# A change to a kernel

A Trainium2 kernel in raw Bass. Each change is traced through the code before it is run; then its result is given, and at the end why.

## The inputs

From the reference program:

~~~python
kernel_name = 'mk_hybrid_d1_jaxref_r8_6d8276'
~~~

The reference program's inputs, by name, type and shape:

~~~text
L0_attn_a_x: float32 [4, 1024, 256]
L0_attn_a_W_rvk: float32 [768, 256]
L0_attn_a_W_out: float32 [256, 256]
L0_attn_a_time_decay: float32 [256]
L0_attn_a_time_first: float32 [256]
L0_attn_b_wq: float32 [256, 256]
L0_attn_b_bq: float32 [256]
L0_attn_b_wk: float32 [256, 256]
L0_attn_b_bk: float32 [256]
L0_attn_b_wv: float32 [256, 256]
L0_attn_b_bv: float32 [256]
L0_attn_b_wg: float32 [256, 256]
L0_attn_b_bg: float32 [256]
L0_attn_b_wo: float32 [256, 256]
L0_attn_b_bo: float32 [256]
L0_attn_b_gn_w: float32 [256]
L0_attn_b_gn_b: float32 [256]
L0_attn_b_gamma: float32 [16]
L0_ffn_router_w: float32 [256, 64]
L0_ffn_router_bias: float32 [64]
L0_ffn_wg: float32 [64, 256, 64]
L0_ffn_wu: float32 [64, 256, 64]
L0_ffn_wd: float32 [64, 64, 256]
L0_ffn_swg: float32 [2, 256, 256]
L0_ffn_swu: float32 [2, 256, 256]
L0_ffn_swd: float32 [2, 256, 256]
~~~

## The kernel

This version passes the check below. Parts that the changes do not touch are left out, as marked.

~~~python
from contextlib import ExitStack
import concourse.bass as bass
from concourse import mybir
P = 128
F32 = mybir.dt.float32
BF16 = mybir.dt.bfloat16
I32 = mybir.dt.int32
U32 = mybir.dt.uint32
ALU = mybir.AluOpType
ACT = mybir.ActivationFunctionType
AX_X = mybir.AxisListType.X
EPS = 1e-5
class Arena:
    def __init__(self, tensor, floats):
        self.tensor, self.floats, self.at = tensor, floats, 0
    def take(self, *shape, at=None):
        n = 1
        for s in shape:
            n *= s
        start = self.at if at is None else at
        assert start + n <= self.floats, (start, n, self.floats)
        if at is None:
            self.at += n
        piece = self.tensor[:, start:start + n]
        if len(shape) == 2:
            piece = piece.rearrange("p (a b) -> p a b", a=shape[0])
        if len(shape) == 3:
            piece = piece.rearrange("p (a b c) -> p a b c", a=shape[0], b=shape[1])
        if len(shape) == 4:
            piece = piece.rearrange("p (a b c d) -> p a b c d", a=shape[0], b=shape[1], c=shape[2])
        return piece
class Sems:
    def __init__(self, nc, ctx, phase):
        self.nc, self.phase, self.known = nc, phase, {}
        ctx.callback(self.release)
    def __call__(self, name):
        if name not in self.known:
            self.known[name] = self.nc.alloc_semaphore(name=f"{self.phase}_{name}")
# ... lines 39 to 42 left out
class Chain:
    def __init__(self, engine, sem, per_turn=0, turn=0, before=0):
        self.engine, self.sem, self.n = engine, sem, 0
        self.base = per_turn * turn + before
    def step(self, instruction):
        self.n += 1
        instruction.then_inc(self.sem, 1)
    def settled(self):
        self.engine.wait_ge(self.sem, self.base + self.n)
    def link(self, instruction):
        self.step(instruction)
        self.settled()
# ... lines 55 to 58 left out
def time_mix(nc, k, x, w_rvk, w_out, time_decay, time_first):
    B, T, C = x.shape
    TB = T // P
    CH = C // P
    N = 512
    BLK = N // P
    HALVES = B * T // N
    UNITS = HALVES * CH
    RING = 4
    R_MIN = 36.0
    assert T == 2 * N and CH == 2 and BLK == 4 and 2 * C == N
    arena = k.arena
    arena.at = 0
# ... lines 72 to 82 left out
    xn = arena.take(2, BLK, C)
# ... lines 84 to 88 left out
    wa = arena.take(RING, N)
    wb = arena.take(RING, N)
    a2 = arena.take(RING, N)
    b2 = arena.take(RING, N)
    er = arena.take(RING, N)
    vs = arena.take(RING, N)
# ... lines 95 to 100 stand in the diff
    with ExitStack() as ctx:
        sem = Sems(nc, ctx, "mix")
        rkv = [[ctx.enter_context(nc.psum_tensor(f"mix_{g}{c}", [P, N], F32)) for g in "kvr"] for c in range(2)]
        banks = [ctx.enter_context(nc.psum_tensor(f"mix_{g}", [P, N], F32)) for g in ("tp", "op")]
        block = ctx.enter_context(nc.Block())
        @block.sync
        def _(sp):
            for g in range(HALVES):
                sp.dma_start(k.res[:, BLK * g:BLK * (g + 1), :], xv[g]).then_inc(sem(f"x{g}"), 16)
# ... lines 110 to 116 stand in the diff
                .then_inc(sem("tm"), 16)
            act.dma_start(first, time_first.rearrange("(h p) -> p h", p=P), allow_slow_non_contiguous=True)\
# ... lines 119 to 122 left out
            steps = Chain(act, sem("exp_steps"))
            act.wait_ge(sem("leads"), 1)
            def copy_transposes(g):
                for c in range(CH):
                    act.wait_ge(sem("tp_full"), CH * g + c + 1)
                    act.activation(xnt[:, g % 2, c, :], banks[c][:, :], ACT.Copy).then_inc(sem("tp_read"), 1)
            def exps(n):
                c, i = place(n)[2], n % RING
                _, pv, pr = rkv[n % 2]
# ... lines 132 to 137 left out
                act.sem_inc(sem("rkv_free"), 1)
# ... lines 139 to 163 left out
        def _(pe):
# ... lines 165 to 176 left out
            def project(n):
# ... lines 178 to 181 left out
                for which, bank in zip((2, 1, 0), rkv[n % 2]):
                    at = which * C + c * P
# ... lines 184 to 187 left out
            def output(g):
                pe.wait_ge(sem("y_ready"), CH * (g + 1))
                for i, bank in enumerate(banks):
# ... lines 191 to 193 left out
                    for j in range(2):
                        at = (2 * i + j) * P
# ... lines 196 to 212 left out
        def _(pool):
# ... lines 214 to 239 left out
        def _(dve):
# ... lines 241 to 247 left out
            steps = Chain(dve, sem("steps"))
# ... lines 249 to 256 left out
            def statistics(g):
                dve.wait_ge(sem(f"x{g}"), 16)
                for j in range(BLK):
                    steps.step(dve.bn_stats(stats[:, g, j, :], k.res[:, BLK * g + j, :]))
                steps.settled()
                for j in range(BLK):
                    steps.step(dve.bn_aggr(moments[:, g, j, :], stats[:, g, j, :]))
                steps.settled()
                dve.tensor_scalar(rstd[:, g], moments[:, g, :, 1], EPS, None, ALU.add).then_inc(sem("var_ready"), 1)
            def normalise(g):
# ... lines 267 to 269 left out
                for j in range(BLK):
                    dve.tensor_scalar(xn[:, g % 2, j, :], k.res[:, BLK * g + j, :], moments[:, g, j, 0:1],
                                      rstd[:, g, j:j + 1], ALU.subtract, ALU.mult).then_inc(sem("xn_ready"), 1)
            def differences(n):
                _, h, c = place(n)
# ... lines 275 to 279 left out
                dve.scalar_tensor_tensor(delta[:, n % RING, :], pk[:, :], decay[:, c:c + 1], o[:, c, before],
                                         ALU.add, ALU.subtract).then_inc(sem("delta_ready"), 1)
            def states(n):
# ... lines 283 to 288 left out
                dve.wait_ge(sem("steps"), steps.n - 1)
                steps.link(dve.tensor_tensor_scan(p[:, b % 2, c, after], a2[:, i, :], bv2, p[:, b % 2, c, start],
                                                  ALU.mult, ALU.add))
                dve.sem_inc(sem("pq_ready"), 1)
# ... lines 293 to 296 left out
            def add_output(g):
                for j in range(2):
                    dve.wait_ge(sem("op_full"), 2 * g + j + 1)
                    tiles = k.res[:, BLK * g + 2 * j:BLK * g + 2 * j + 2, :]
# ... lines 301 to 309 left out
            for n in range(UNITS + 3):
# ... lines 311 to 319 left out
                    add_output((n - 4) // 2)
                if 2 <= n < UNITS + 2:
# ... lines 322 to 350 stand in the diff
                weight = k.gate[:, bass.ds(2 * pair + j, 1), i:i + 1].rearrange("p o i -> p (o i)")
                dve.scalar_tensor_tensor(tile, self.ring[:, place + j, i, :], weight, tile, ALU.mult, ALU.add)\
                    .then_inc(self.sem("added"), 1)
    def settled(self, dve, pairs):
        dve.wait_ge(self.sem("added"), 2 * self.K * pairs)
def experts(nc, k, phase, turn, router_w, router_bias, w_gu, w_d, sw_gu, sw_d, out=None):
    NT, D = k.res.shape[1], k.res.shape[2]
    E = router_w.shape[1]
    F = w_d.shape[1]
    K = 4
    KH = D // P
    BLK = 4
    N = BLK * P
    NB = NT // BLK
# ... lines 365 to 374 stand in the diff
    hot = [arena.take(BLK * K * E // 2).bitcast(BF16).rearrange("p (t e) -> p t e", e=E) for _ in range(LRING)]
    chosen = arena.take(BLK * E // 2).bitcast(BF16)
    biased = arena.take(BLK, E)
    logit = [arena.take(BLK, E) for _ in range(LRING)]
    place = arena.take(BLK, E)
# ... lines 380 to 384 left out
    wd = arena.take(E, D, at=0)
    arena.at = E * D
    wgu = arena.take(KH, E, 2 * F)
    slot, gate = k.slot, k.gate
# ... lines 389 to 392 left out
    rows = arena.take(2, E).bitcast(I32)
# ... lines 394 to 409 left out
    rw = arena.take(KH, E)
    bias = arena.take(BLK, E)
    stats = arena.take(BLK, 6)
    moments = arena.take(NB, BLK, 2)
    rstd = arena.take(NB, BLK)
# ... lines 415 to 433 stand in the diff
    AHEAD = 2
    LANDED = 16 * BLK * K
    WD_LOADS = NB + 3
    with ExitStack() as ctx:
        sem = Sems(nc, ctx, phase + "_route")
# ... lines 439 to 444 left out
        block = ctx.enter_context(nc.Block())
        @block.sync
        def _(sp):
            sp.dma_start(rw, router_w.rearrange("(h p) n -> p h n", p=P)).then_inc(sem("rw"), 16)
            for j in range(BLK):
                sp.dma_start(bias[:, j, :], router_bias.rearrange("(o e) -> o e", o=1).to_broadcast([P, E]))\
                    .then_inc(sem("rw"), 16)
            sp.dma_start(sgu, sw_gu.rearrange("(h p) n -> p h n", p=P)).then_inc(sem("shared_w"), 16)
            sp.dma_start(sd, sw_d.rearrange("(j p) n -> p j n", p=P)).then_inc(sem("shared_w"), 16)
# ... lines 454 to 460 stand in the diff
                if n == NB - 3:
                    sp.wait_ge(sem("tile_expert"), 1)
                    sp.dma_start(slots.expert.rearrange("(p j) -> p j", j=2), tile_expert_i[0:NX // 2])\
                        .then_inc(sem("expert_out"), 16)
                    sp.wait_ge(sem("expert_out"), 16)
                    sp.dma_start(expert_row[0:1], slots.expert.rearrange("(o n) -> o n", o=1)).then_inc(sem("expert_in"), 16)
# ... lines 467 to 475 stand in the diff
        def _(pe):
            def transposes(n, h):
                pe.wait_ge(sem("xn_done"), BLK * (n + 1))
                if n or h:
                    pe.wait_ge(sem("tp_read"), KH * n + h)
# ... lines 481 to 484 left out
            def logits(n):
                pe.wait_ge(sem("tp_read"), KH * (n + 1))
# ... lines 487 to 505 left out
            def gate_up(n, j):
                q = SH * n + j
                pe.wait_ge(sem("tp_read"), KH * (n + 1))
                if q >= 2:
                    pe.wait_ge(sem("sht_ready"), q - 1)
                for bank, at in ((gate_ps[q % 2], j * P), (up_ps[q % 2], (SH + j) * P)):
                    for h in range(KH):
                        last = pe.matmul(bank[:, :], sgu[:, h, at:at + P], xnt[:, n % TRING, h, :],
                                         start=h == 0, stop=h == KH - 1)
                last.then_inc(sem("gu_full"), 1)
            def down(n, half):
                pe.wait_ge(sem("sht_ready"), SH * (n + 1))
                if n or half:
                    pe.wait_ge(sem("down_read"), 2 * n + half)
                for i in range(2):
                    at = (2 * half + i) * P
                    for m in range(SH):
                        last = pe.matmul(down_ps[:, i, :], sht[:, (SH * n + m) % HRING, at:at + P], sd[:, m, :],
                                         start=m == 0, stop=m == SH - 1)
                last.then_inc(sem("down_full"), 1)
# ... lines 526 to 545 left out
            for n in range(NB):
# ... lines 547 to 559 left out
                down(n, 1)
        @block.scalar
        def _(act):
            act.preload_act_table(ACT.Silu)
# ... lines 564 to 570 stand in the diff
                if n >= TRING:
                    act.wait_ge(sem("gu_full"), SH * (n - TRING + 1))
                    act.wait_ge(sem("lg_full"), n - TRING + 1)
                act.activation(xnt[:, n % TRING, h, :], tp[:, :], ACT.Copy).then_inc(sem("tp_read"), 1)
            def keep_logits(n):
# ... lines 576 to 578 left out
                act.activation(logit[n % LRING], lg[:, :, :], ACT.Copy).then_inc(sem("lg_copied"), 1)
            def silu(n, j):
                q = SH * n + j
                act.wait_ge(sem("gu_full"), q + 1)
                if q >= 2:
                    act.wait_ge(sem("sht_ready"), q - 1)
                act.activation(sg[:, q % 2, :], gate_ps[q % 2][:, :], ACT.Silu).then_inc(sem("sg_ready"), 1)
# ... lines 586 to 615 left out
            act.activation(gate, gate, ACT.Exp).then_inc(sem("gate_exps"), 1)
        @block.gpsimd
        def _(pool):
            pool.iota(tile_no[0:NX // 2], [[P, 2]], base=0, channel_multiplier=2 * P,
                      allow_small_or_imprecise_dtypes=True).then_inc(sem("tables"), 1)
            powers = Chain(pool, sem("power_steps"))
            def power(first, end):
                pool.wait_ge(sem("var_ready"), end)
                powers.link(pool.tensor_tensor(rstd[:, first:end], rstd[:, first:end],
                                               k.minus_half[:, 0:BLK * (end - first)].rearrange("p (n j) -> p n j", j=BLK),
# ... lines 626 to 645 stand in the diff
        @block.vector
        def _(dve):
            steps = Chain(dve, sem("steps"))
            def statistics(n):
                for j in range(BLK):
                    steps.step(dve.bn_stats(stats[:, j, :], k.res[:, BLK * n + j, :]))
                steps.settled()
                for j in range(BLK):
                    steps.step(dve.bn_aggr(moments[:, n, j], stats[:, j, :]))
                steps.settled()
                steps.step(dve.tensor_scalar(rstd[:, n], moments[:, n, :, 1], EPS, None, ALU.add))
                steps.link(dve.tensor_scalar(offset[:, n], moments[:, n, :, 0], -1.0, None, ALU.mult))
                dve.sem_inc(sem("var_ready"), 1)
            def choose(n):
                hots = hot[n % LRING]
                by_choice = hots.rearrange("p (t i) e -> p t i e", i=K)
                sums = chosen.rearrange("p (t e) -> p t e", e=E)
                dve.wait_ge(sem("lg_full"), n + 1)
                steps.link(dve.tensor_tensor(biased, lg[:, :, :], bias, ALU.add))
                dve.sem_inc(sem("lg_biased"), 1)
                for j in range(BLK):
                    steps.step(dve.max(best[:, j, :], biased[:, j, :]))
                steps.settled()
# ... lines 669 to 677 stand in the diff
                dve.sem_inc(sem("chosen_ready"), 1)
            def slots_of(n):
# ... lines 680 to 689 left out
                dve.sem_inc(sem("ranks_read"), 1)
# ... lines 691 to 705 left out
                by_choice = hot[n % LRING].rearrange("p (t i) e -> p t i e", i=K)
# ... lines 707 to 715 left out
                dve.sem_inc(sem("slots_ready"), 1)
# ... lines 717 to 721 left out
            def pick_gates(n):
                by_choice = hot[n % LRING].rearrange("p (t i) e -> p t i e", i=K)
                dve.wait_ge(sem("lg_copied"), n + 1)
                steps.link(dve.tensor_tensor(picked.rearrange("p (t i) e -> p t i e", i=K), by_choice,
                                             logit[n % LRING].unsqueeze(2).to_broadcast([P, BLK, K, E]), ALU.mult))
                steps.link(dve.tensor_reduce(gate[:, BLK * n:BLK * (n + 1), :].rearrange("p t i -> p (t i)"), picked,
                                             AX_X, ALU.add))
                dve.sem_inc(sem("picks_done"), 1)
            def multiply(n, j):
                q = SH * n + j
                dve.wait_ge(sem("sg_ready"), q + 1)
                if q >= HRING:
                    dve.wait_ge(sem("down_full"), 2 * ((q - HRING) // SH + 1))
                dve.tensor_tensor(sht[:, q % HRING, :], sg[:, q % 2, :], up_ps[q % 2][:, :], ALU.mult)\
                    .then_inc(sem("sht_ready"), 1)
            def add_down(n, half):
                dve.wait_ge(sem("down_full"), 2 * n + half + 1)
                tiles = k.res[:, BLK * n + 2 * half:BLK * n + 2 * half + 2, :]
                dve.tensor_tensor(tiles, tiles, down_ps[:, :, :], ALU.add).then_inc(sem("down_read"), 1)
            def name_pages():
# ... lines 742 to 744 left out
                dve.wait_ge(sem("tables"), 1)
# ... lines 746 to 750 left out
                dve.sem_inc(sem("tile_expert"), 1)
            for n in range(5):
                statistics(n)
# ... lines 754 to 767 stand in the diff
                    multiply(n, 1)
                    add_down(n - 1, 1)
                if n + AHEAD < NB:
# ... lines 771 to 778 stand in the diff
                add_down(n, 0)
            add_down(NB - 1, 1)
            steps.link(dve.tensor_reduce(gate_max, gate, AX_X, ALU.max))
            steps.link(dve.tensor_tensor(gate, gate, gate_max.unsqueeze(2).to_broadcast([P, NT, K]), ALU.subtract))
            dve.sem_inc(sem("gates_shifted"), 1)
            dve.wait_ge(sem("gate_exps"), 1)
            steps.link(dve.tensor_reduce(gate_sum, gate, AX_X, ALU.add))
            steps.link(dve.reciprocal(gate_sum, gate_sum))
            steps.link(dve.tensor_tensor(gate, gate, gate_sum.unsqueeze(2).to_broadcast([P, NT, K]), ALU.mult))
    with ExitStack() as ctx:
        sem = Sems(nc, ctx, phase + "_exp")
# ... lines 790 to 798 stand in the diff
            row = expert_row[0:1, 2 * first:2 * (first + RING)]
            _, values = nc.values_load_multi_w_load_instructions(
                row, engines=[engine], min_val=0, max_val=E - 1,
# ... lines 802 to 836 stand in the diff
                pe.wait_ge(sem(f"x_in{n % XRING}"), 16 * (n // XRING + 1))
                if n >= 2:
                    pe.wait_ge(sem("xt_read"), n - 1)
                for j in range(2):
                    for h in range(KH):
# ... lines 842 to 844 left out
            def hidden(n):
                pe.wait_ge(sem("weights_ready"), 2 * (n + 1))
                pe.wait_ge(sem("xt_read"), n + 1)
                if n >= 2:
                    pe.wait_ge(sem("ht_ready"), n - 1)
# ... lines 850 to 884 stand in the diff
                    act.wait_ge(sem("ht_ready"), n - 1)
                act.activation(sig[F:2 * F, n % 2], h_ps[n % 2][0:F, 0:2 * P], ACT.Silu).then_inc(sem("sig_ready"), 1)
# ... lines 887 to 947 stand in the diff
                sp.dma_start(view[:, tiles, :], k.res[:, tiles, :]).then_inc(sem("stored"), 16)
            sp.wait_ge(sem("stored"), 16 * OUTS)
def retention(nc, k, w_qk, w_vg, w_o, b_q, b_k, b_vg, b_o, gn_w, gn_b, gamma, batches):
    B = batches
    NT, D = k.res.shape[1], k.res.shape[2]
    TB = NT // B
    HEADS = gamma.shape[0]
    DH = D // HEADS
# ... lines 956 to 958 left out
    BLK = 4
# ... lines 960 to 964 left out
    arena = k.arena
    arena.at = 0
# ... lines 967 to 981 left out
    xn = arena.take(TB, D)
# ... lines 983 to 997 left out
    update = arena.take(CH, P)
    ret = arena.take(CH, T)
    square = arena.take(CH, T, at=masked_at)
    sums = arena.take(2, CH)
    minus_mean = arena.take(CH)
# ... lines 1003 to 1012 stand in the diff
        pj = [bank(f"pj{i}") for i in range(2)]
# ... lines 1014 to 1034 left out
        block = ctx.enter_context(nc.Block())
        @block.sync
        def _(sp):
            def rows(dst, src, width):
                sp.dma_start(dst, src.rearrange("(o n) -> o n", o=1).to_broadcast([P, width])).then_inc(sem("w"), 16)
# ... lines 1040 to 1058 left out
            W = 2 * P + 1
            for c in range(CH):
                for par in range(2):
                    src = bass.AP(tensor=powers_dram.tensor, offset=(c * HC + par) * W + 1,
                                  ap=[[1, P], [2 * W, GR], [1, P]])
# ... lines 1064 to 1069 stand in the diff
            def transpose_x(b, h, first=False):
                pe.wait_ge(sem("tp_read"), tp_project(b, h, first) + 1)
# ... lines 1072 to 1078 left out
            def project(b, h, uses):
                pe.wait_ge(sem("xnt_ready"), CH * (H * b + h + 1))
                for m in uses:
# ... lines 1082 to 1085 left out
                    if m < PJ_T:
                        weights = wqk[:, :, m * P:(m + 1) * P] if m < 2 * CH else wvg[:, :, D + (m - 2 * CH) * P:][:, :, 0:P]
# ... lines 1088 to 1096 left out
            def chunks(b):
                def output_of(j):
# ... lines 1099 to 1104 left out
                    for c in range(CH):
                        cols = slice(c * P, (c + 1) * P)
# ... lines 1107 to 1118 left out
                for j in range(TB):
                    here = slice(j * P, (j + 1) * P)
# ... lines 1121 to 1124 left out
                    for c in range(CH):
                        for g in range(GR):
                            if c == 0:
                                pe.wait_ge(sem("sc_read"), GR * (TB * b + j) + g + 1)
                            rows = slice(2 * DH * g, 2 * DH * (g + 1))
# ... lines 1130 to 1148 left out
            def output(b):
                for i in range(TB // 2):
# ... lines 1151 to 1153 left out
                    for j in range(2):
                        for c in range(CH):
                            at = (2 * i + j) * P
# ... lines 1157 to 1184 left out
        def _(act):
# ... lines 1186 to 1300 left out
        def _(dve):
# ... lines 1302 to 1305 left out
            def statistics(b, h):
                choices.settled(dve, TB // 2 * b + BLK // 2 * (h + 1))
                steps = Chain(dve, sem("ln_steps"), (2 * BLK + 1) * H, b, (2 * BLK + 1) * h)
                for j in range(BLK):
                    steps.step(dve.bn_stats(stats[:, j, :], one_tile(k.res, TB * b + BLK * h + j)))
                steps.settled()
                dve.sem_inc(sem("stats_complete"), 1)
                for j in range(BLK):
                    steps.step(dve.bn_aggr(moments[:, j, :], stats[:, j, :]))
                steps.settled()
                steps.step(dve.tensor_scalar(rstd, moments[:, :, 1], EPS, None, ALU.add))
                steps.settled()
                dve.sem_inc(sem("var_ready"), 1)
# ... lines 1319 to 1329 left out
            def keep_values(b, h):
                for m in range(PJ_T, PJ_USES):
                    dve.wait_ge(sem("pj_full"), pj_project(b, h) + m + 1)
                    for i in range(2):
                        t = BLK * h + 2 * (m - PJ_T) + i
                        place = values[:, t].rearrange("p g (s d) -> p g s d", d=DH)[:, :, 0:3:2, :]
# ... lines 1336 to 1384 left out
            def gate(b):
# ... lines 1386 to 1395 left out
            def output(b):
                dve.wait_ge(sem("bias_added"), b + 1)
                for i in range(TB // 2):
                    dve.wait_ge(sem("rt_full"), RT_TURN * b + TB + 2 + i + 1)
                    tiles = k.res[:, bass.ds(TB * b + 2 * i, 2), :]
# ... lines 1401 to 1418 left out
            dve.sem_inc(sem("parity"), 1)
# ... lines 1420 to 1429 left out
            dve.sem_inc(sem("sc_read"), GR)
# ... lines 1431 to 1463 left out
class Kept:
    CONSTS = 7
    def __init__(self, nc, ctx):
        def sb(name, shape, dt):
            return ctx.enter_context(nc.sbuf_tensor(name, shape, dt))
        self.nc = nc
        self.ident = sb("ident", [P, P], F32)
        self.gate = sb("gate", [P, 32, 4], F32)[:, :, :]
        self.ones_bf = sb("ones_bf", [P, P], BF16)
        self.tri_bf = sb("tri_bf", [P, P], BF16)
# ... lines 1474 to 1480 stand in the diff
        self.res = sb("residual", [P, 32, 256], F32)
        self.slots = Slots(nc, 32 * P, 256, 64, 4)
# ... lines 1483 to 1502 stand in the diff
        pool.wait_ge(made, self.CONSTS)
        pool.affine_select(out=self.ident[:, :], in_=self.ident[:, :], compare_op=ALU.not_equal, fill=1.0, base=0,
                           pattern=[[-1, P]], channel_multiplier=1).then_inc(self.const_ready, 1)
        pool.affine_select(out=self.tri_bf[:, :], in_=self.tri_bf[:, :], compare_op=ALU.is_gt, fill=0.0, base=0,
                           pattern=[[1, P]], channel_multiplier=-1).then_inc(self.const_ready, 1)
        pool.wait_ge(self.const_ready, 2)
        pool.sem_inc(self.const_ready, self.CONSTS - 2)
# ... lines 1510 to 1517 left out
def kernel(**inputs):
# ... lines 1519 to 1523 left out
    D = g[a + "x"].shape[-1]
# ... lines 1525 to 1556 left out
~~~

## The check

Each version is built for the chip and then run in the instruction-level simulator with its race detector on. The run must end, and the outputs must be finite and agree with the reference within bounds. A version can fail by a data race, a semaphore race, a deadlock, NaN or inf, wrong values, a read of memory that it has not written, or a refusal by the build. The simulator fills memory that was never written with NaN and refuses most reads of bytes that still belong to an earlier tile.

## Change 1, to the kernel above

~~~diff
--- before.py
+++ after.py
@@ -95,6 +95,7 @@
     num = arena.take(RING, N)
     bv2 = arena.take(N)
     yt = arena.take(2, CH, N)
+    assert arena.at <= k.ZERO_AT
     xv = x.rearrange("b (h t p) c -> (b h) p t c", p=P, t=BLK)
     def place(n):
         return n // (2 * CH), n // CH % 2, n % CH
@@ -110,7 +111,7 @@
                 if g == 0:
                     sp.dma_start(wrvk, w_rvk.rearrange("(h p) n -> p h n", p=P)).then_inc(sem("w"), 16)
                     sp.dma_start(wout, w_out.rearrange("(h p) n -> p h n", p=P)).then_inc(sem("w"), 16)
-            k.zero_slots(sp)
+            k.zero_slots(sp, 1, range(k.ZEROINGS))
         @block.scalar
         def _(act):
             act.dma_start(decay, time_decay.rearrange("(h p) -> p h", p=P), allow_slow_non_contiguous=True)\
@@ -322,29 +323,40 @@
                     outputs(n - 2)
             dve.wait_ge(sem("op_read"), 2 * HALVES)
 class Slots:
+    TAIL = 8
+    NOWHERE = 32768
     def __init__(self, nc, tokens, width, experts, choices):
         self.tiles = tokens * choices // P + experts
-        self.width = width
-        self.x = nc.dram_tensor("slots_x", (self.tiles * P, width), F32, kind="Internal").ap()
+        self.pairs = tokens * choices
+        assert self.pairs <= self.NOWHERE
+        self.x = [nc.dram_tensor(f"slots_x{turn}", (self.tiles * P, width + tail), F32, kind="Internal").ap()
+                  for turn, tail in ((1, 0), (2, self.TAIL))]
         self.y = nc.dram_tensor("slots_y", (self.tiles * P, width), F32, kind="Internal").ap()
+        self.y_of = nc.dram_tensor("pairs_y", (self.pairs, width), F32, kind="Internal").ap()
         self.expert = nc.dram_tensor("slots_expert", (self.tiles,), I32, kind="Internal").ap()
 class Choices:
-    def __init__(self, k, sem, ring):
-        self.k, self.sem, self.ring = k, sem, ring
+    def __init__(self, k, sem, ring, transfers):
+        self.k, self.sem, self.ring, self.transfers = k, sem, ring, transfers
         self.G, self.K = ring.shape[1], ring.shape[2]
+    def free(self, engine, t):
+        if t >= self.G:
+            engine.wait_ge(self.sem("added"), 2 * self.K * ((t - self.G) // 2 + 1))
     def gather(self, pool, t):
-        if t >= self.G:
-            pool.wait_ge(self.sem("added"), 2 * self.K * ((t - self.G) // 2 + 1))
+        self.free(pool, t)
         for i in range(self.K):
             pool.indirect_dma_start(out=self.ring[:, t % self.G, i, :], in_=self.k.slots.y, out_offset=None,
                                     in_offset=bass.IndirectOffsetOnAxis(ap=self.k.slot[:, t, i:i + 1], axis=0))\
                 .then_inc(self.sem(f"in{t % self.G}"), 16)
+    def load(self, sp, t):
+        self.free(sp, t)
+        rows = self.k.slots.y_of.rearrange("(t p i) d -> t p i d", p=P, i=self.K)
+        sp.dma_start(self.ring[:, t % self.G], rows[t]).then_inc(self.sem(f"in{t % self.G}"), 16)
     def add_pair(self, dve, pair, turn, place):
         k = self.k
         for i in range(self.K):
             for j in range(2):
                 if i == 0:
-                    dve.wait_ge(self.sem(f"in{place + j}"), 16 * self.K * turn + 16 * self.K)
+                    dve.wait_ge(self.sem(f"in{place + j}"), 16 * self.transfers * turn + 16 * self.transfers)
                 else:
                     dve.wait_ge(self.sem("added"), 2 * self.K * pair + 2 * i + j - 1)
                 tile = one_tile(k.res, 2 * pair + j)
@@ -365,10 +377,13 @@
     SH = sw_d.shape[0] // P
     NX = k.slots.tiles
     slots = k.slots
+    scatters = out is not None
+    x_slots = slots.x[turn - 1]
+    W = x_slots.shape[1]
     arena = k.arena
     arena.at = 0
     TRING, LRING, HRING = 3, 3, SH + 2
-    xn = arena.take(NT, D)
+    xn = arena.take(NT, W)
     XN_END = arena.at
     sgu = arena.take(KH, 2 * SH * P)
     SGU_END = arena.at
@@ -415,19 +430,26 @@
     offset = arena.take(NB, BLK)
     best = arena.take(BLK, 8)
     which = arena.take(BLK, 8).bitcast(U32)
-    choice = arena.take(BLK * K)
+    choices_of = arena.take(BLK, K)
     xnt = arena.take(TRING, KH * N).rearrange("p r (h n) -> p r h n", n=N)
     sg = arena.take(2, N)
     sht = arena.take(HRING, N)
     arena.at = at_experts
-    XRING, YRING, RING = 6, 4, 8
-    xin = arena.take(XRING, 2, D)
-    xt = arena.take(2, 2 * KH * P)
+    XRING, XTRING, YRING, RING = (8, 2, 4, 8) if scatters else (6, 3, 4, 8)
+    xin = arena.take(XRING, 2, W)
+    xt = arena.take(XTRING, 2 * KH * P)
     weights = arena.take(3, 2, KH, 2 * F)
     sig = arena.take(2, 2 * P)
-    ht = arena.take(2, 2 * P)
-    wd_pair = arena.take(2, D)
+    ht = arena.take(3, 2 * P)
+    wd_pair = arena.take(3, D)
     ytile = arena.take(YRING, 2, D)
+    if scatters:
+        every_expert = arena.take(NX).bitcast(I32)
+        hits = arena.take(4, K)
+        target = arena.take(4)
+        goes_to = arena.take(NX).bitcast(I32)
+    else:
+        assert arena.at <= k.ZERO_AT
     arena.at = at_experts
     G = 8
     chosen_y = arena.take(G, K, D)
@@ -454,7 +476,7 @@
             sp.dma_start(wgu, w_gu.rearrange("(h p) e n -> p h e n", p=P)).then_inc(sem("wgu"), 16)
             def load_down(first, end):
                 sp.dma_start(wd[0:F, first:end], w_d[first:end].rearrange("e f d -> f e d")).then_inc(k.wd_in, 16)
-            assert XN_END == NB * BLK * D and SGU_END % D == 0
+            assert XN_END % D == 0 and SGU_END % D == 0
             scratch_end = -(-SCRATCH_END // D)
             load_down(scratch_end, E)
             for n in range(NB):
@@ -467,9 +489,9 @@
                     sp.wait_ge(sem("picks_done"), NB)
                     load_down(SGU_END // D, scratch_end)
                 sp.wait_ge(sem(f"landed{n}"), LANDED)
-                load_down(BLK * n, BLK * (n + 1))
+                load_down(BLK * n * W // D, BLK * (n + 1) * W // D)
             sp.wait_ge(sem("gu_full"), SH * NB)
-            load_down(NT, SGU_END // D)
+            load_down(XN_END // D, SGU_END // D)
             sp.wait_ge(sem("expert_in"), 16)
             sp.wait_ge(sem("wgu"), 16)
         @block.tensor
@@ -564,7 +586,7 @@
             def normalise(n):
                 act.wait_ge(sem("moments_ready"), n + 1)
                 for j in range(BLK):
-                    act.activation(xn[:, BLK * n + j, :], k.res[:, BLK * n + j, :], ACT.Identity,
+                    act.activation(xn[:, BLK * n + j, 0:D], k.res[:, BLK * n + j, :], ACT.Identity,
                                    bias=offset[:, n, j:j + 1], scale=rstd[:, n, j:j + 1]).then_inc(sem("xn_done"), 1)
             def keep_transposes(n, h):
                 act.wait_ge(sem("tp_full"), KH * n + h + 1)
@@ -626,20 +648,24 @@
                                                ALU.pow))
                 pool.tensor_tensor(offset[:, first:end], offset[:, first:end], rstd[:, first:end], ALU.mult)\
                     .then_inc(sem("moments_ready"), end - first)
+            if scatters:
+                pool.iota(xn[:, :, D + K:D + 2 * K], [[K * P, NT], [1, K]], base=-slots.NOWHERE, channel_multiplier=K,
+                          allow_small_or_imprecise_dtypes=True).then_inc(sem("tables"), 1)
             power(0, 1)
             power(1, 2)
             power(2, 6)
-            pool.wait_ge(k.slots_zeroed, 16 * k.ZEROINGS)
+            pool.wait_ge(k.slots_zeroed, 16 * k.ZEROINGS * turn)
+            pool.wait_ge(sem("tables"), 2 if scatters else 1)
             for n in range(NB):
                 pool.wait_ge(sem("xn_done"), BLK * (n + 1))
                 pool.wait_ge(sem("slots_ready"), n + 1)
                 for j in range(BLK):
                     t = BLK * n + j
                     for i in range(K):
-                        pool.indirect_dma_start(out=slots.x, in_=xn[:, t, :], in_offset=None,
+                        pool.indirect_dma_start(out=x_slots, in_=xn[:, t, :], in_offset=None,
                                                 out_offset=bass.IndirectOffsetOnAxis(ap=slot[:, t, i:i + 1], axis=0))\
                             .then_inc(sem(f"landed{n}"), 16)
-                if n == 0:
+                if n == 1:
                     power(6, 8)
             for n in range(NB):
                 pool.wait_ge(sem(f"landed{n}"), LANDED)
@@ -669,9 +695,11 @@
                 for j in range(BLK):
                     steps.step(dve.max_index(which[:, j, :], best[:, j, :], biased[:, j, :]))
                 steps.settled()
-                steps.link(dve.tensor_copy(choice.rearrange("p (t i) -> p t i", i=K), which[:, :, 0:K]))
-                steps.link(dve.tensor_tensor(hots, k.iota64[:, 0:E].unsqueeze(1).to_broadcast([P, BLK * K, E]),
-                                             choice.unsqueeze(2).to_broadcast([P, BLK * K, E]), ALU.is_equal))
+                choice = xn[:, BLK * n:BLK * (n + 1), D:D + K] if scatters else choices_of
+                steps.link(dve.tensor_copy(choice, which[:, :, 0:K]))
+                steps.link(dve.tensor_tensor(by_choice,
+                                             k.iota64[:, 0:E].unsqueeze(1).unsqueeze(1).to_broadcast([P, BLK, K, E]),
+                                             choice.unsqueeze(3).to_broadcast([P, BLK, K, E]), ALU.is_equal))
                 steps.link(dve.tensor_tensor(sums, by_choice[:, :, 0, :], by_choice[:, :, 1, :], ALU.add))
                 for i in range(2, K):
                     steps.link(dve.tensor_tensor(sums, sums, by_choice[:, :, i, :], ALU.add))
@@ -754,14 +782,11 @@
             choose(0)
             statistics(5)
             slots_of(0)
+            multiply(0, 0)
             choose(1)
-            statistics(6)
-            statistics(7)
+            multiply(0, 1)
             slots_of(1)
-            multiply(0, 0)
-            multiply(0, 1)
             pick_gates(0)
-            pick_gates(1)
             for n in range(NB):
                 if n:
                     multiply(n, 0)
@@ -771,8 +796,13 @@
                     choose(n + AHEAD)
                 multiply(n, 2)
                 multiply(n, 3)
+                if n == 0:
+                    statistics(6)
+                    statistics(7)
                 if n + AHEAD < NB:
                     slots_of(n + AHEAD)
+                    if n == 0:
+                        pick_gates(1)
                     pick_gates(n + AHEAD)
                 if n + AHEAD == NB - 1:
                     name_pages()
@@ -790,9 +820,11 @@
         xt_ps, h_ps = [[ctx.enter_context(nc.psum_tensor(f"{phase}_{g}{i}", [P, 512], F32)) for i in range(2)]
                        for g in ("ext", "eh")]
         y_ps = [ctx.enter_context(nc.psum_tensor(f"{phase}_ey{i}", [P, 2, 512], F32)) for i in range(2)]
-        x_v = slots.x.rearrange("(s p t) d -> s p t d", p=P, t=2)
+        x_v = x_slots.rearrange("(s p t) d -> s p t d", p=P, t=2)
         y_v = slots.y.rearrange("(s p t) d -> s p t d", p=P, t=2)
         NP = NX // 2
+        HIDDEN, DOWN = 2, 4
+        Y_LANDED = 32 if scatters else 16
         assert NP % RING == 0
         block = ctx.enter_context(nc.Block())
         def load_experts(engine, held, first):
@@ -802,35 +834,37 @@
                 skip_runtime_bounds_check_because="tile_expert is an index below 64 by its mask")
             for at in range(RING):
                 held[first + at] = values[2 * at:2 * at + 2]
+        def copy_weights(engine, expert, n, j):
+            return engine.tensor_copy(weights[:, n % 3, j], wgu[:, :, bass.ds(expert, 1), :].rearrange("p h o n -> p h (o n)"))
+        def down_of(expert):
+            return wd[0:F, bass.ds(expert, 1), :].rearrange("p o n -> p (o n)")
         @block.sync
         def _(sp):
             def load(n):
                 if n >= XRING:
                     sp.wait_ge(sem("xt_full"), n - XRING + 1)
+                    if scatters:
+                        sp.wait_ge(sem("targets"), (n - XRING) // 2 + 1)
                 sp.dma_start(xin[:, n % XRING], x_v[n]).then_inc(sem(f"x_in{n % XRING}"), 16)
             def store(n):
                 sp.wait_ge(sem("y_kept"), n + 1)
                 sp.dma_start(y_v[n], ytile[:, n % YRING]).then_inc(sem(f"y_out{n % YRING}"), 16)
-            for n in range(XRING - 1):
+            if scatters:
+                sp.dma_start(every_expert, slots.expert.rearrange("(o n) -> o n", o=1).to_broadcast([P, NX]))\
+                    .then_inc(sem("every_expert"), 16)
+            for n in range(XRING):
                 load(n)
-            for n in range(NP):
-                if n + XRING - 1 < NP:
-                    load(n + XRING - 1)
-                store(n)
-            for place in range(YRING):
-                sp.wait_ge(sem(f"y_out{place}"), 16 * NP // YRING)
-        @block.gpsimd
-        def _(pool):
-            held = {}
-            for n in range(NP):
-                if n % RING == 0:
-                    load_experts(mybir.EngineType.Pool, held, n)
-                if n >= 3:
-                    pool.wait_ge(sem("h_full"), n - 2)
-                for j in range(2):
-                    pool.tensor_copy(weights[:, n % 3, j],
-                                     wgu[:, :, bass.ds(held[n][j], 1), :].rearrange("p h o n -> p h (o n)"))\
-                        .then_inc(sem("weights_ready"), 1)
+            if scatters:
+                for n in range(XRING, NP):
+                    load(n)
+            else:
+                for s in range(NP + DOWN):
+                    if s + XRING < NP:
+                        load(s + XRING)
+                    if s >= DOWN:
+                        store(s - DOWN)
+                for place in range(YRING):
+                    sp.wait_ge(sem(f"y_out{place}"), Y_LANDED * NP // YRING)
         @block.tensor
         def _(pe):
             def transposes(n):
@@ -850,35 +884,36 @@
                 for j in range(2):
                     for h in range(KH):
                         last = pe.matmul(h_ps[n % 2][:, j * P:(j + 1) * P], weights[:, n % 3, j, h, :],
-                                         xt[:, n % 2, (j * KH + h) * P:(j * KH + h + 1) * P],
+                                         xt[:, n % XTRING, (j * KH + h) * P:(j * KH + h + 1) * P],
                                          start=h == 0, stop=h == KH - 1)
                 last.then_inc(sem("h_full"), 1)
             def down(n):
                 pe.wait_ge(sem("ht_ready"), n + 1)
-                pe.wait_ge(sem("wd_ready"), n + 1)
+                for j in range(2):
+                    pe.wait_ge(sem(f"wd_ready{j}"), n + 1)
                 if n >= 2:
                     pe.wait_ge(sem("y_kept"), n - 1)
                 for j in range(2):
                     rows = slice(j * F, (j + 1) * F)
-                    last = pe.matmul(y_ps[n % 2][:, j, 0:D], ht[rows, n % 2, j * P:(j + 1) * P],
-                                     wd_pair[rows, n % 2, :], start=True, stop=True)
+                    last = pe.matmul(y_ps[n % 2][:, j, 0:D], ht[rows, n % 3, j * P:(j + 1) * P],
+                                     wd_pair[rows, n % 3, :], start=True, stop=True)
                 last.then_inc(sem("y_full"), 1)
-            for s in range(NP + 3):
+            for s in range(NP + DOWN):
                 if s < NP:
                     transposes(s)
-                if 1 <= s < NP + 1:
-                    hidden(s - 1)
-                if s >= 3:
-                    down(s - 3)
+                if HIDDEN <= s < NP + HIDDEN:
+                    hidden(s - HIDDEN)
+                if s >= DOWN:
+                    down(s - DOWN)
         @block.scalar
         def _(act):
             act.preload_act_table(ACT.Silu)
             held = {}
             def keep_xt(n):
                 act.wait_ge(sem("xt_full"), n + 1)
-                if n >= 2:
-                    act.wait_ge(sem("h_full"), n - 1)
-                act.activation(xt[:, n % 2], xt_ps[n % 2][:, :], ACT.Copy).then_inc(sem("xt_read"), 1)
+                if n >= XTRING:
+                    act.wait_ge(sem("h_full"), n - XTRING + 1)
+                act.activation(xt[:, n % XTRING], xt_ps[n % 2][:, :], ACT.Copy).then_inc(sem("xt_read"), 1)
             def silu(n):
                 act.wait_ge(sem("h_full"), n + 1)
                 if n >= 2:
@@ -887,61 +922,120 @@
             def stage_down(n):
                 if n == 0:
                     act.wait_ge(k.wd_in, 16 * WD_LOADS * turn)
-                if n >= 2:
-                    act.wait_ge(sem("y_full"), n - 1)
-                for j in range(2):
-                    copied = act.activation(wd_pair[j * F:(j + 1) * F, n % 2, :],
-                                            wd[0:F, bass.ds(held[n][j], 1), :].rearrange("p o n -> p (o n)"), ACT.Copy)
-                copied.then_inc(sem("wd_ready"), 1)
-            for s in range(NP + 2):
+                if n % RING == 0:
+                    load_experts(mybir.EngineType.Activation, held, n)
+                if n >= 3:
+                    act.wait_ge(sem("y_full"), n - 2)
+                for j in range(0 if scatters else 1, 2):
+                    act.activation(wd_pair[j * F:(j + 1) * F, n % 3, :], down_of(held[n][j]), ACT.Copy)\
+                        .then_inc(sem(f"wd_ready{j}"), 1)
+            for s in range(NP + HIDDEN):
                 if s < NP:
                     keep_xt(s)
-                if 1 <= s < NP + 1:
-                    silu(s - 1)
-                if s >= 2:
-                    if (s - 2) % RING == 0:
-                        load_experts(mybir.EngineType.Activation, held, s - 2)
-                    stage_down(s - 2)
+                if s >= HIDDEN:
+                    silu(s - HIDDEN)
+                    stage_down(s - HIDDEN)
+        @block.gpsimd
+        def _(pool):
+            if scatters:
+                for n in range(NP):
+                    if n % 2 == 0:
+                        pool.wait_ge(sem("targets"), n // 2 + 1)
+                    pool.wait_ge(sem("y_kept"), n + 1)
+                    for j in range(2):
+                        pool.indirect_dma_start(
+                            out=slots.y_of, in_=ytile[:, n % YRING, j, :], in_offset=None, bounds_check=slots.pairs - 1,
+                            oob_is_err=False, out_offset=bass.IndirectOffsetOnAxis(
+                                ap=goes_to[:, 2 * n + j:2 * n + j + 1], axis=0))\
+                            .then_inc(sem(f"y_out{n % YRING}"), 16)
+                for place in range(YRING):
+                    pool.wait_ge(sem(f"y_out{place}"), Y_LANDED * NP // YRING)
+                return
+            held = {}
+            def gate_up(n):
+                if n % RING == 0:
+                    load_experts(mybir.EngineType.Pool, held, n)
+                if n >= 3:
+                    pool.wait_ge(sem("h_full"), n - 2)
+                for j in range(2):
+                    copy_weights(pool, held[n][j], n, j).then_inc(sem("weights_ready"), 1)
+            def stage_down(n):
+                if n == 0:
+                    pool.wait_ge(k.wd_in, 16 * WD_LOADS * turn)
+                if n >= 3:
+                    pool.wait_ge(sem("y_full"), n - 2)
+                pool.tensor_copy(wd_pair[0:F, n % 3, :], down_of(held[n][0])).then_inc(sem("wd_ready0"), 1)
+            for s in range(NP + HIDDEN):
+                if s < NP:
+                    gate_up(s)
+                if s >= HIDDEN:
+                    stage_down(s - HIDDEN)
         @block.vector
         def _(dve):
+            held = {}
+            steps = Chain(dve, sem("target_steps"))
+            def gate_up(n):
+                if n % RING == 0:
+                    load_experts(mybir.EngineType.DVE, held, n)
+                if n >= 3:
+                    dve.wait_ge(sem("h_full"), n - 2)
+                for j in range(2):
+                    copy_weights(dve, held[n][j], n, j).then_inc(sem("weights_ready"), 1)
+            def find_targets(n):
+                for i in range(2):
+                    dve.wait_ge(sem(f"x_in{(n + i) % XRING}"), 16 * ((n + i) // XRING + 1))
+                tails = xin[:, n % XRING:n % XRING + 2, :, D:].rearrange("p s t d -> p (s t) d")
+                here = every_expert[:, 2 * n:2 * n + 4].unsqueeze(2).to_broadcast([P, 4, K])
+                steps.link(dve.tensor_tensor(hits, tails[:, :, 0:K], here, ALU.is_equal))
+                steps.link(dve.tensor_tensor(hits, hits, tails[:, :, K:2 * K], ALU.mult))
+                steps.link(dve.tensor_reduce(target, hits, AX_X, ALU.add))
+                steps.link(dve.tensor_scalar(goes_to[:, 2 * n:2 * n + 4], target, float(slots.NOWHERE), None, ALU.add))
+                dve.sem_inc(sem("targets"), 1)
             def multiply(n):
                 dve.wait_ge(sem("sig_ready"), n + 1)
-                if n >= 2:
-                    dve.wait_ge(sem("y_full"), n - 1)
+                if n >= 3:
+                    dve.wait_ge(sem("y_full"), n - 2)
                 for j in range(2):
                     cols = slice(j * P, (j + 1) * P)
-                    product = dve.tensor_tensor(ht[j * F:(j + 1) * F, n % 2, cols], sig[F:2 * F, n % 2, cols],
+                    product = dve.tensor_tensor(ht[j * F:(j + 1) * F, n % 3, cols], sig[F:2 * F, n % 2, cols],
                                                 h_ps[n % 2][F:2 * F, cols], ALU.mult)
                 product.then_inc(sem("ht_ready"), 1)
             def keep_y(n):
                 dve.wait_ge(sem("y_full"), n + 1)
                 if n >= YRING:
-                    dve.wait_ge(sem(f"y_out{n % YRING}"), 16 * (n // YRING))
+                    dve.wait_ge(sem(f"y_out{n % YRING}"), Y_LANDED * (n // YRING))
                 dve.tensor_copy(ytile[:, n % YRING], y_ps[n % 2][:, :, 0:D]).then_inc(sem("y_kept"), 1)
-            for s in range(NP + 2):
-                if s < NP:
-                    multiply(s)
-                if s >= 2:
-                    keep_y(s - 2)
+            if scatters:
+                gate_up(0)
+                gate_up(1)
+                dve.wait_ge(sem("every_expert"), 16)
+                find_targets(0)
+            for s in range(HIDDEN, NP + DOWN + 1):
+                if s > DOWN:
+                    keep_y(s - DOWN - 1)
+                if scatters and s < NP:
+                    gate_up(s)
+                    if s % 2:
+                        find_targets(s - 1)
+                if s < NP + HIDDEN:
+                    multiply(s - HIDDEN)
     if out is None:
         return
     with ExitStack() as ctx:
         sem = Sems(nc, ctx, phase + "_sum")
-        choices = Choices(k, sem, chosen_y)
+        choices = Choices(k, sem, chosen_y, 1)
         block = ctx.enter_context(nc.Block())
         @block.vector
         def _(dve):
             with dve.Fori(0, NT // G) as g:
                 for pair in range(G // 2):
                     choices.add_pair(dve, G // 2 * g + pair, g, 2 * pair)
-        @block.gpsimd
-        def _(pool):
-            for t in range(NT):
-                choices.gather(pool, t)
         @block.sync
         def _(sp):
             OUTS = NT // G
             view = out.rearrange("b (t p) c -> p (b t) c", p=P)
+            for t in range(NT):
+                choices.load(sp, t)
             for g in range(OUTS):
                 tiles = slice(g * G, (g + 1) * G)
                 sp.wait_ge(sem("added"), K * G * (g + 1))
@@ -1003,10 +1097,11 @@
     group_scale = arena.take(CH)
     G = 4
     chosen_y = arena.take(G, k.gate.shape[2], D)
+    assert arena.at <= k.ZERO_AT
     powers_dram = nc.dram_tensor("gamma_powers", (HEADS, 2 * P + 1), F32, kind="Internal").ap()
     with ExitStack() as ctx:
         sem = Sems(nc, ctx, "ret")
-        choices = Choices(k, sem, chosen_y)
+        choices = Choices(k, sem, chosen_y, k.gate.shape[2])
         def bank(name):
             return ctx.enter_context(nc.psum_tensor(f"ret_{name}", [P, N], F32))
         tp, rt = bank("tp"), bank("rt")
@@ -1064,6 +1159,11 @@
                     sp.dma_start(turned[:, :, c, par, :], src).then_inc(sem("decay"), 16)
                 src = bass.AP(tensor=powers_dram.tensor, offset=c * HC * W + P + 1, ap=[[W, HC], [0, DH], [1, P]])
                 sp.dma_start(q_decay[:, c, :], src).then_inc(sem("decay"), 16)
+            PAIRS = NT // 2
+            for pair in range(TB // 2, PAIRS):
+                sp.wait_ge(sem("added"), 2 * choices.K * (pair + 1))
+                k.zero_slots(sp, 2, range(k.ZEROINGS * (pair - TB // 2) // (PAIRS - TB // 2),
+                                          k.ZEROINGS * (pair + 1 - TB // 2) // (PAIRS - TB // 2)))
         @block.tensor
         def _(pe):
             pe.wait_ge(sem("w"), 16 * LOADS)
@@ -1474,7 +1574,6 @@
         self.iota64 = sb("iota64", [P, 64], F32)
         self.minus_half = sb("minus_half", [P, 64], F32)
         self.ones_f = sb("ones_f", [P, 64], F32)
-        self.zero = sb("empty_slots", [P, 4 * 256], F32)
         self.const_made = ctx.enter_context(nc.semaphore("const_made"))
         self.const_ready = ctx.enter_context(nc.semaphore("const_ready"))
         self.slot = sb("slot", [P, 32, 4], I32)[:, :, :]
@@ -1483,20 +1582,23 @@
         self.ZEROINGS = self.slots.tiles // 4
         self.wd_in = ctx.enter_context(nc.semaphore("wd_in"))
         self.slots_zeroed = ctx.enter_context(nc.semaphore("slots_zeroed"))
-        floats = 43008
+        floats = 44288
         self.arena = Arena(sb("arena", [P, floats], F32), floats)
-    def zero_slots(self, sp, parts=None):
+        self.ZERO_AT = floats - 4 * (256 + Slots.TAIL)
+        self.zero = self.arena.take(4 * (256 + Slots.TAIL), at=self.ZERO_AT)
+    def zero_slots(self, sp, turn, parts):
         sp.wait_ge(self.const_ready, self.CONSTS)
-        rows = self.slots.x.rearrange("(n p r) d -> n p (r d)", p=P, r=4)
-        for n in range(self.ZEROINGS) if parts is None else parts:
-            sp.dma_start(rows[n], self.zero[:, :]).then_inc(self.slots_zeroed, 16)
+        x = self.slots.x[turn - 1]
+        rows = x.rearrange("(n p r) d -> n p (r d)", p=P, r=4)
+        for n in parts:
+            sp.dma_start(rows[n], self.zero[:, 0:4 * x.shape[1]]).then_inc(self.slots_zeroed, 16)
     def make_constants(self, pool):
         made = self.const_made
         pool.memset(self.ident[:, :], 0.0).then_inc(made, 1)
         pool.memset(self.tri_bf[:, :], 1.0).then_inc(made, 1)
         pool.memset(self.ones_bf[:, :], 1.0).then_inc(made, 1)
         pool.memset(self.minus_half[:, :], -0.5).then_inc(made, 1)
-        pool.memset(self.zero[:, :], 0.0).then_inc(made, 1)
+        pool.memset(self.zero, 0.0).then_inc(made, 1)
         pool.memset(self.ones_f[:, :], 1.0).then_inc(made, 1)
         pool.iota(self.iota64[:, :], [[1, 64]], base=0, channel_multiplier=0,
                   allow_small_or_imprecise_dtypes=True).then_inc(made, 1)
~~~

### Trace

1. Hunks in order.
- time_mix: an assert on `arena.at`; `k.zero_slots(sp, 1, ...)`.
- Slots and Choices: two `slots.x` tensors (256 and 264 wide), new `y_of`, new `load`, and `transfers` in the "in" waits.
- experts, set-up: `xn` is W wide, `choices_of`, ring sizes, `every_expert`, `hits`, `target`, `goes_to`.
- SP route: `load_down` ranges. ACT: `xn[..., 0:D]`.
- Pool route: iota into the `xn` tail, "tables" to 2, `power(6, 8)` after n == 1.
- DVE route: `choice` in `xn`, reordered statistics, multiplies and picks.
- Expert loop: PE lag 2/4, ht and wd_pair rings of 3, `wd_ready0/1`; gate copies on Pool (turn 1) or DVE (turn 2); scatter into `y_of`.
- Sum: SP loads. retention: turn 2 zeroing.
- Kept: `zero` moves into the arena, now 44288 floats.

2. Does SBUF still fit? Bytes per partition: arena 44288·4 = 177152; residual 32768; ident, gate, slot 512 each = 1536; ones_bf, tri_bf, iota64, minus_half, ones_f 256 each = 1280. The sum is 212736. The Trainium skill's SBUF page gives about 208 KiB = 212992 usable. Little remains, and every `sb` call of Kept is printed. It fits narrowly.

3. Do the arena pieces fit? E=64, D=256, F=64: wd and wgu end at 32768. Turn 1 adds 3072+1536+1536+512+768+768+2048 = 10240, giving 43008 against ZERO_AT = 44288−1056 = 43232: 224 floats for pieces before `at_experts`. Turn 2 adds 4224+1024+1536+512+768+768+2048+192+16+4+192 = 11284, giving 44052: 236 left. The lines that place `at_experts` are left out. The limits 224 and 236 look fitted to one another; no printed line breaks them.

4. Is `zero` overwritten while a zeroing reads it? The mix and retention asserts keep them below it. Turn 1 route takes about 9600 floats past `at_experts`, to about 42.6 K; turn 1 experts are asserted. Turn 2 experts do overlap it (44052 > 43232), but Pool's route waits `16 * k.ZEROINGS * turn` = 1536 first, and the expert block follows that route block. Closed by that wait.

5. Are all turn 2 slots zeroed? NT=32; with T=1024, TB=8 and PAIRS=16. Pair 4 does parts 0..4, pair 9 does 20..24, pair 15 does 44..48: 48 transfers. Row views are 4·264 = 1056 wide, equal to the `zero` slice; turn 1 uses 1024. Waits on "added" reach 8·16 = 128, the increments of sixteen pairs.

6. Does wd land on live `xn`? Turn 2 XN_END = 32·264 = 8448 = 33·256, so the assert holds. n=0 loads experts 0..4, floats to 1024 of 1056; n=1 4..8, to 2048 of 2112; n=7 28..33, to 8448. Each end is floored within rows whose landing was awaited. If SH=4 (`multiply(n, 3)` is last), SGU_END = 10496 = 41·256. The load count is 1+1+8+1 = NB+3, still WD_LOADS.

7. Who writes the tail before the scatter reads 264 columns? DVE writes D:D+4 through `tensor_copy(choice, ...)`, before `slots_ready`. Pool's iota writes D+4:D+8 and raises "tables"; Pool waits for 2. The values are t·512 + 4p + i − 32768, all exact in fp32. `name_pages` waits for "tables" ≥ 1; could the second iota meet that alone? Both are Pool instructions, and each core takes its share in order, so all finish the first before all finish the second. The four-dimensional compare has P plus three free dims, as `pick_gates` already had.

8. Can the reordered route deadlock? Power(6,8) now follows scatter 1, and statistics 6 and 7 follow multiply(0,3). Scatter 1 needs `slots_ready` 2, which is before the loop; choose(2) needs only moments from power(2,6). The loop cannot close unless ACT normalises block 6 before silu(0,3). ACT's order is in left-out lines, so this remains open. For multiply(0,0) before choose(1): logits(1) depends on choose(0), not on a later DVE step. Hot slot 0 is rewritten by choose(3), after pick_gates(0); pick_gates(1) and (2) run in trip 0, before it.

9. Turn 2 expert pipeline, DVE: gate_up 0 and 1, targets 0; s=2: gate_up(2), multiply(0); s=5: keep_y(0), gate_up(5), targets(4), multiply(3). PE step 4: transposes(4), hidden(2) needing weights 6 and ht 1, down(0). So keep_y(0) and gate_up(5), which needs `h_full` 3, are both met by PE step 4. In the middle, s=50: keep_y(45) needs down(45), PE step 49, whose hidden(47) needs multiply(45) from DVE step 47. With XTRING=2, keep_xt(n) needs hidden(n−2), PE step n, after transposes(n); that needs multiply(n−4), DVE step n−2. No cycle. Last trip s=100 does keep_y(95).

10. xin reuse: load(n) waits for `xt_full` n−7 and "targets" (n−8)//2+1. targets(s−1) at odd s needs load(s); that needs (s−7)/2 target groups, while (s−1)/2 already exist. Slices `n % 8 : +2` start even, so they end at 8 or below. s=95 produces targets 94, the last.

11. ht and wd_pair, ring of 3: writers wait for `y_full` ≥ n−2, that is down(n−3). h_ps ring of 2: hidden(n) waits for ht_ready n−1. Weights ring: `h_full` n−2. In turn 1, Pool and ACT write different partition halves and PE waits for both `wd_ready` semaphores. Pool at s=8 loads the next sixteen expert values while `held[6][0]` and `held[7][0]` are still to be used; up to 18 values are live. The register allocation is in no printed line, so that stays unsettled.

12. Are targets right? A live slot has one of four choices equal to its tile's expert, so the sum is pair−32768 and `goes_to` = pair. An empty slot has zero tails, giving 32768 even for expert 0; the bound 16383 with `oob_is_err=False` drops it. `p s t d` order gives column 2n+2s+t, matching `every_expert[:, 2n:2n+4]`. Each pair has one writer, so `y_of` is wholly written. Each `link` waits before the next read, which the Trainium skill's VectorE page requires for a same-engine read after write.

13. ytile: two scatters raise `y_out` by 32; keep_y waits for 32·(n//4), and Pool ends with 32·96/4 = 768. Since only a full multiple is awaited and the slot's next scatters follow keep_y, the DMA page's warning about shared partial counts does not bite. The sum then loads pair t·512+4p+i as `(t p i)`, one DMA per tile, and waits 16·g+16. The same `added` wait guards ring reuse.

14. Weighing: no printed line produces a fault. The open points are ACT's normalise order, the small arena margins and live registers. The riskiest new access is the `goes_to` scatter with `ytile`, closed by `pool.wait_ge(sem("targets"), n // 2 + 1)` and the `y_kept` wait. The forecast is a pass.

Verdict before the run: it passes the check (chance of passing: 74 in 100).

### Result

The version passed the check. It also gave the right result on a Trainium2 chip.

## Why change 1 passed

A near version failed with a data race:

~~~text
RaceCondition: Serialization hazard (Pool instruction with Q7 core 4 writing SBUF partitions 64-79 then Pool instruction with Q7 core 0 writing SBUF partitions 64-79): the earlier instruction is Pool instruction #261 and engine Pool is only synchronized with Pool instructions through #255 when the current instruction issues; two Q7 cores both reading, or both writing, the same 16 SBUF partitions at the same time can corrupt data and hang the Pool engine (seen on trn2 hardware). Make the Pool engine wait for the earlier instruction's completion before it issues the current one.
Earlier instruction:
[cut]
~~~

From that version to this one:

~~~diff
--- before.py
+++ after.py
@@ -927,5 +927,5 @@
                 if n >= 3:
                     act.wait_ge(sem("y_full"), n - 2)
-                for j in range(2 if scatters else 1):
+                for j in range(0 if scatters else 1, 2):
                     act.activation(wd_pair[j * F:(j + 1) * F, n % 3, :], down_of(held[n][j]), ACT.Copy)\
                         .then_inc(sem(f"wd_ready{j}"), 1)
@@ -965,5 +965,5 @@
                 if n >= 3:
                     pool.wait_ge(sem("y_full"), n - 2)
-                pool.tensor_copy(wd_pair[F:2 * F, n % 3, :], down_of(held[n][1])).then_inc(sem("wd_ready1"), 1)
+                pool.tensor_copy(wd_pair[0:F, n % 3, :], down_of(held[n][0])).then_inc(sem("wd_ready0"), 1)
             for s in range(NP + HIDDEN):
                 if s < NP:
~~~

The easiest place to break is the turn 1 Pool stream, where whole-height weight copies and half-height down copies alternate with no Pool self-wait printed between them. `copy_weights` writes `weights[:, n % 3, j]` from partition 0, so core 4 writes partitions 64-79. This version's down copy is `pool.tensor_copy(wd_pair[0:F, n % 3, :], down_of(held[n][0]))`. Source and destination both start at 0, so core k again stays on partitions 16k to 16k+15 (F is 64). Successive copies keep each core on its own partitions.

The near version wrote `wd_pair[F:2 * F, n % 3, :]`. Cores are counted from the operand's start, so core 0 wrote 64-79. The message names that: core 4 writing 64-79 in #261, then core 0 writing 64-79, with Pool synchronized only through #255. The pair is likely a `copy_weights` and the down copy after it; the message shown does not name the lines. The waits on `h_full` and `y_full` concern earlier trips and do not order it. ACT now takes the upper half through `range(0 if scatters else 1, 2)`.

The deciding rule comes from the message. The GPSIMD page adds that consecutive Pool instructions are no barrier between cores.

The trace in hindsight. The forecast was right. 

The deciding line was reached only in step 11, "Pool and ACT write different partition halves and PE waits for both". That is true, but the step never assigns Q7 cores to those halves, and the near version also satisfies it. Step 14 ranks the `goes_to` scatter riskiest, so the risk that broke the near version was left unexamined.

The step 3 margins, the ACT order in step 8 and the live registers in step 11 rested on left-out lines or unseen allocation. The pass settles them for this build and these runs: it built, ended and was correct, on a chip too.

To carry over. When a change adds a partial-partition copy to a Pool stream, count the Q7 cores from each operand's start partition and check that the neighbouring Pool instructions put the same core on the same 16 partitions, or that Pool waits for the earlier one.
